# Source columns copied on chip for two slots of every four pairs instead of one, with semaphores per slot, four peeled iterations and an early square-root activation

A Trainium2 kernel in raw Bass, reviewed for correctness before it was run.

## The reference

~~~python
import numpy as np
import jax
import jax.numpy as jnp
def _softmax(x, axis=-1):
    return jax.nn.softmax(x, axis=axis)
def _gelu(x):
    return jax.nn.gelu(x, approximate=True)
def _silu(x):
    return jax.nn.silu(x)
def _sigmoid(x):
    return jax.nn.sigmoid(x)
def _layernorm(x, axis=-1, eps=1e-05):
    m = jnp.mean(x, axis=axis, keepdims=True)
    v = jnp.var(x, axis=axis, keepdims=True)
    return (x - m) / jnp.sqrt(v + eps)
def _scatter_add(tgt, idx, src, axis=0):
    return tgt.at[idx].add(src)
def _segment_sum(src, seg, n):
    return jax.ops.segment_sum(src, seg, n)
kernel_name = 'mk_gnn_resnorm_d1_gnn_r8_6c7342'
def setup_inputs(seed: int=0):
    np.random.seed(seed)
    _w = jnp.asarray
    def _rec_inputs():
        import jax
        import jax.numpy as jnp
        _gk = jax.random.key(seed)
        x = -0.0005121 + 1.001 * jax.random.normal(jax.random.fold_in(_gk, 1), (12500, 64), jnp.float32)
        _s = jax.random.randint(jax.random.fold_in(_gk, 2), (100000,), 0, 12500, jnp.int32)
        _d = jax.random.randint(jax.random.fold_in(_gk, 3), (100000,), 0, 12500, jnp.int32)
        _loop = jnp.arange(12500, dtype=jnp.int32)
        src = jnp.concatenate([_s, _d, _loop])
        dst = jnp.concatenate([_d, _s, _loop])
        _o = jnp.argsort(dst, stable=True)
        src = src[_o]
        dst = dst[_o]
        edge_attr_32 = 0.000216709 + 1.00012 * jax.random.normal(jax.random.fold_in(_gk, 12), (212500, 32), jnp.float32)
        return (x, src, dst, edge_attr_32)
    x, src, dst, edge_attr_32 = _rec_inputs()
    def _L0_gnn_setup():
        import jax, jax.numpy as jnp
        import numpy as np
        N_NODES = 6250
        N_EDGES = 100000
        D_NODE = 64
        D_EDGE = 32
        D_HID = 128
        def _mlp(x, W1, b1, W2, b2):
            return jax.nn.relu(x @ W1 + b1) @ W2 + b2
        key = jax.random.key(seed)
        ks = jax.random.split(key, 12)
        inp = {'nodes': jax.random.normal(ks[0], (N_NODES, D_NODE), dtype=jnp.float32), 'row': jax.random.randint(ks[1], (N_EDGES,), 0, N_NODES, dtype=jnp.int32), 'col': jax.random.randint(ks[2], (N_EDGES,), 0, N_NODES, dtype=jnp.int32), 'edge_features': jax.random.normal(ks[3], (N_EDGES, D_EDGE), dtype=jnp.float32)}
        d_in_msg = 2 * D_NODE + D_EDGE
        inp['mW1'] = jax.random.normal(ks[4], (d_in_msg, D_HID), dtype=jnp.float32) / np.sqrt(d_in_msg)
        inp['mb1'] = jnp.zeros((D_HID,), dtype=jnp.float32)
        inp['mW2'] = jax.random.normal(ks[5], (D_HID, D_NODE), dtype=jnp.float32) / np.sqrt(D_HID)
        inp['mb2'] = jnp.zeros((D_NODE,), dtype=jnp.float32)
        d_in_upd = 2 * D_NODE
        inp['uW1'] = jax.random.normal(ks[6], (d_in_upd, D_HID), dtype=jnp.float32) / np.sqrt(d_in_upd)
        inp['ub1'] = jnp.zeros((D_HID,), dtype=jnp.float32)
        inp['uW2'] = jax.random.normal(ks[7], (D_HID, D_NODE), dtype=jnp.float32) / np.sqrt(D_HID)
        inp['ub2'] = jnp.zeros((D_NODE,), dtype=jnp.float32)
        return inp
    _L0_gnn_all = _L0_gnn_setup()
    _L0_gnn_in = {k: v for k, v in _L0_gnn_all.items() if k in ('mW1', 'mb1', 'mW2', 'mb2', 'uW1', 'ub1', 'uW2', 'ub2')}
    del _L0_gnn_all
    return {'x': x, 'src': src, 'dst': dst, 'edge_attr_32': edge_attr_32, 'L0_gnn_mW1': _L0_gnn_in['mW1'], 'L0_gnn_mb1': _L0_gnn_in['mb1'], 'L0_gnn_mW2': _L0_gnn_in['mW2'], 'L0_gnn_mb2': _L0_gnn_in['mb2'], 'L0_gnn_uW1': _L0_gnn_in['uW1'], 'L0_gnn_ub1': _L0_gnn_in['ub1'], 'L0_gnn_uW2': _L0_gnn_in['uW2'], 'L0_gnn_ub2': _L0_gnn_in['ub2']}
def reference(x, src, dst, edge_attr_32, L0_gnn_mW1, L0_gnn_mb1, L0_gnn_mW2, L0_gnn_mb2, L0_gnn_uW1, L0_gnn_ub1, L0_gnn_uW2, L0_gnn_ub2):
    import jax
    import jax.numpy as jnp
    def _L0_gnn_ref(nodes, row, col, edge_features, mW1, mb1, mW2, mb2, uW1, ub1, uW2, ub2):
        import jax, jax.numpy as jnp
        import numpy as np
        N_NODES = 6250
        N_EDGES = 100000
        D_NODE = 64
        D_EDGE = 32
        D_HID = 128
        def _mlp(x, W1, b1, W2, b2):
            return jax.nn.relu(x @ W1 + b1) @ W2 + b2
        msg_in = jnp.concatenate([nodes[row], nodes[col], edge_features], axis=-1)
        messages = _mlp(msg_in, mW1, mb1, mW2, mb2)
        aggregated = jax.ops.segment_sum(messages, col, num_segments=nodes.shape[0])
        upd_in = jnp.concatenate([nodes, aggregated], axis=-1)
        return _mlp(upd_in, uW1, ub1, uW2, ub2)
    x = _layernorm(x + _L0_gnn_ref(x, src, dst, edge_attr_32, L0_gnn_mW1, L0_gnn_mb1, L0_gnn_mW2, L0_gnn_mb2, L0_gnn_uW1, L0_gnn_ub1, L0_gnn_uW2, L0_gnn_ub2), axis=-1)
    return x
_drawn_inputs = setup_inputs
def setup_inputs(seed=0):
    import zlib
    import numpy as np
    out = dict(_drawn_inputs(seed))
    spreads = {'L0_gnn_mb1': (0.0, 0.1),
     'L0_gnn_mb2': (0.0, 0.1),
     'L0_gnn_ub1': (0.0, 0.437),
     'L0_gnn_ub2': (0.0, 0.358)}
    factors = {}
    for name, (base, spread) in spreads.items():
        noise = np.random.default_rng([zlib.crc32(name.encode()), seed]).standard_normal(out[name].shape)
        drawn = base * np.exp(spread * noise) if base else spread * noise
        out[name] = jnp.asarray(drawn.astype(out[name].dtype))
    for name, factor in factors.items():
        out[name] = (out[name] * factor).astype(out[name].dtype)
    return out
~~~

## The kernel before

This version passed the check below.

Parts that the change does not touch are left out, as marked.

~~~python
from contextlib import ExitStack
import concourse.bass as bass
from concourse import mybir
F32 = mybir.dt.float32
I32 = mybir.dt.int32
ALU = mybir.AluOpType
ACT = mybir.ActivationFunctionType
AX_X = mybir.AxisListType.X
P = 128
N, E = 12500, 212500
D, DE, H = 64, 32, 128
EPS = 1e-5
TILES = 4
GE = TILES * P
PT = 2 * TILES
PW = PT * P
NG = -(-E // GE)
PAIRS = -(-E // PW)
SLOTS = 4
ITERS = PAIRS // SLOTS
LAST_PAIR = PAIRS - 1
LAST_COUNT = E - LAST_PAIR * PW
TAIL = LAST_COUNT - GE
ET = -(-E // P)
WIN = P - DE
WMAX = N - WIN
NC = 256
NP = NC // 2
CHUNKS = N // NC
LAST = (N - CHUNKS * NC) // 2
LAG = 6
ENDS = CHUNKS + 1 - (ITERS - LAG)
NEAR_END = PAIRS - 3
XC = PT * P
XN = N // XC
XLAST = (N - XN * XC) // 4
XL = 2
TABLE = [(q, P if q < XN else XLAST) for q in range(XN + 1)]
RAW = 6
FIRST = RAW + 1
PREP = 3
DFIRST = 6 * SLOTS
SI, SR = LAST_PAIR // 3, 3
ZEROS_ACT = (1, 3)
ZEROS_DVE = (0, 2, 4, 5, 6)
Q_FITS = 7
Q_WEIGHTS = 8
Q_DST = 4
Q_PAIRS = 8
X_AFTER = {0: 3, 1: 4, 3: 5, 5: 6}
CLEAR = 4096
AHEAD, UPD, Y, CENTER, SQUARES, SCALE, STORE, PUT = -1, 0, 1, 2, 3, 4, 5, 6
STAGES = ((AHEAD, UPD), (Y,), (CENTER, SQUARES), (SCALE, PUT))
COL_K = SLOTS - 1
COL_TILE = PT - 1
COL_STEPS = 3
COLS_ACT, COLS_DVE = 24, 18
COLS_DVE_LAST = P - COL_STEPS * COLS_ACT - (COL_STEPS - 1) * COLS_DVE
GR = H + 1
SUM_ROWS = -(-(N + P) // P) * P
assert 0 < COLS_DVE_LAST <= 32 and RAW <= SLOTS + COL_K and LAST_PAIR % SLOTS == COL_K
assert SLOTS < RAW < 2 * SLOTS and sorted(ZEROS_ACT + ZEROS_DVE) == list(range(-(-(XN + 1) // XL)))
assert PAIRS == SLOTS * ITERS == SI * SR + 1 and 0 < TAIL < P and LAST <= NP == P and len(STAGES) == SLOTS
assert N == 2 * (CHUNKS * NP + LAST) and N == 4 * (XN * 2 * P + XLAST) and ENDS == 3
def gnn_kernel(nc, x, xT, srcT, dst, dstT, edgeT, mW1, mb1, mW2T, mb2, uW1, ub1, uW2, ub2, out):
    table_src = nc.dram_tensor("table_src", (N, H), F32, kind="Internal").ap()
    table_dst = nc.dram_tensor("table_dst", (N, H), F32, kind="Internal").ap()
    sums_d = nc.dram_tensor("sums_d", (SUM_ROWS, GR), F32, kind="Internal").ap()
    with ExitStack() as ctx:
        def sb(name, shape, dt=F32):
            return ctx.enter_context(nc.sbuf_tensor(name, shape, dt))
        def pb(name, shape):
            return ctx.enter_context(nc.psum_tensor(name, shape, F32))
        def sem(name):
            return ctx.enter_context(nc.semaphore(name))
# ... lines 76 to 84 left out
        gath = sb("gath", [P, SLOTS, PW])
        onehot = sb("onehot", [P, SLOTS, PT * WIN])
        lhs = sb("lhs", [P, SLOTS, PW])
        rhs = sb("rhs", [P, SLOTS, H])
        xwin = sb("xwin", [D + 1, SLOTS, WIN])
        hid = sb("hid", [P, SLOTS, PW])
        deg = sb("deg", [P, SLOTS])
        place = sb("place", [P, PAIRS])
        lane = sb("lane", [P, 1])
        col_src = sb("col_src", [1, P], I32)
        col_x = sb("col_x", [D, P])
        ident = sb("ident", [P, P])
        iota = sb("iota", [P, WIN])
        ones = sb("ones", [P, P])
        w_src = sb("w_src", [P, H])
        w_dst = sb("w_dst", [D + 1, H])
        mw2t = sb("mw2t", [D, H])
        mb2c = sb("mb2c", [D, D + 1])
        uw1b = sb("uw1b", [D, H])
        w_agg = sb("w_agg", [H, H])
# ... lines 105 to 182 left out
        raw_turned = sem("raw_turned")
        raw_copied = sem("raw_copied")
        raw_pre = sem("raw_pre")
        dst_b_in = [sem(f"dst_b_in{i}") for i in range(SLOTS)]
        edge_in = [sem(f"edge_in{i}") for i in range(SLOTS)]
        win_in = [sem(f"win_in{i}") for i in range(SLOTS)]
        first_wins = sem("first_wins")
        pe_steps = sem("pe_steps")
        rhs_made = sem("rhs_made")
        col_src_in = sem("col_src_in")
        cols_act = sem("cols_act")
        cols_dve = sem("cols_dve")
        col_zero = sem("col_zero")
        gathered = [sem(f"gathered{i}") for i in range(SLOTS)]
        gathered_tail = sem("gathered_tail")
        onehot_made = sem("onehot_made")
        lhs_made = sem("lhs_made")
        hsum_made = sem("hsum_made")
        hid_made = sem("hid_made")
        added = sem("added")
        xrow_in = [sem(f"xrow_in{i}") for i in range(ENDS)]
# ... lines 204 to 234 left out
        block = ctx.enter_context(nc.Block())
        def after(eng, s, value):
            if not isinstance(value, int) or value > 0:
                eng.wait_ge(s, value)
        def let(eng):
            eng.sem_inc(passed, 1)
        def cols(start, count):
            return slice(start, start + count) if isinstance(start, int) else bass.ds(start, count)
        def pair(it, k, back=0):
            it, k = it + (k - back) // SLOTS, (k - back) % SLOTS
            p = it * SLOTS + k
            return None if isinstance(p, int) and not 0 <= p < PAIRS else (p, it, k)
        def is_last(p):
            return isinstance(p, int) and p == LAST_PAIR
        def hot(k, j, m):
# ... lines 250 to 256 left out
            return [(first + j, m) for first, t, m in parts(p) for j in range(t)]
        def count_of(p):
            return LAST_COUNT if is_last(p) else PW
        def steps_for_pre(p):
            return 0 if isinstance(p, int) and p < 0 else p + 2 if is_raw(p) else p
        def steps_for_sum(p):
            return 0 if isinstance(p, int) and p < 0 else p + 3
        def steps_for_window(p):
            return p - 2
        def pairs(eng, step, node, tail, peeled=2):
            for it in range(peeled):
                for k in range(SLOTS):
                    step(it, k)
            with eng.Fori(peeled, LAG) as it:
                for k in range(SLOTS):
                    step(it, k)
            def both(it, c):
                for k in range(SLOTS):
                    step(it, k)
# ... lines 276 to 308 left out
            end(2, SQUARES)
            end(2, SCALE)
            end(2, PUT)
        def is_raw(p):
            return isinstance(p, int) and p < RAW
        def raw(r, j):
            return hid[:, r, j * D:(j + 1) * D] if r < SLOTS else raw_x[:, r - SLOTS, j, :]
        def got(it, k, t):
            first = (RAW + (k - RAW) % SLOTS) // SLOTS
            return (it - first) * (16 * (COL_TILE if k == COL_K else PT)) + 16 * t
        def has_cols(p, k):
            return k == COL_K and not is_raw(p) and not is_last(p)
        def cols_for(it, k):
            at, part = (it + 1, 0) if k == COL_K else (it, k + 1)
            return (at, part) if part < COL_STEPS and not (isinstance(at, int) and not 0 < at < ITERS - 1) else None
        def col_share(part, dve):
            if not dve:
                return part * COLS_ACT, COLS_ACT
            return COL_STEPS * COLS_ACT + part * COLS_DVE, COLS_DVE if part < COL_STEPS - 1 else COLS_DVE_LAST
        def copy_cols(eng, copy, regs, it, part, dve, done):
            at, count = col_share(part, dve)
            if isinstance(it, int) and (it, part) == (1, 0):
                for s in x_in:
                    eng.wait_ge(s, 16)
            eng.wait_ge(col_src_in, it * 16)
            if part == 0 and not (isinstance(it, int) and it == 1):
                eng.wait_ge(pe_steps, steps_for_pre((it - 1) * SLOTS + COL_K))
            let(eng)
            eng.load(regs[0:count], col_src[0:1, at:at + count])
            for i in range(count):
                src = eng.snap(regs[i], min_val=0, max_val=N - 1)
                ins = copy(col_x[:, at + i:at + i + 1], xdeg[0:D, bass.ds(src, 1)])
            ins.then_inc(done, 1)
        def src_by_tile(p, k, j, m):
            ap = idx_all[0:m, p * PT + j:p * PT + j + 1] if isinstance(p, int) else idx[0:m, k, j:j + 1]
            return bass.IndirectOffsetOnAxis(ap=ap, axis=0)
        HALVES = (slice(0, DFIRST * PT), slice(DFIRST * PT, NG * TILES))
        def free(c, slot):
            return c - slot if isinstance(c, int) else c
        def all_nodes(eng, node):
            for k in range(UPD, STORE + 1):
                node(0, k, NP)
# ... lines 351 to 353 left out
            for k in range(UPD, STORE + 1):
                node(CHUNKS, k, LAST)
        def tiles(eng, tile):
            tile(0, P)
            with eng.Fori(1, ET - 1) as t:
                tile(t, P)
            tile(ET - 1, E - (ET - 1) * P)
        def blocks(eng, part):
            part(0, P)
            with eng.Fori(1, N // P) as b:
                part(b, P)
            part(N // P, N % P)
        def stored(eng, phase):
            for k in range(SLOTS):
                eng.wait_ge(rows_stored[phase][k], 16 * sum(q % SLOTS == k for q, _ in TABLE))
        def load_x(eng, i):
            at = slice(i * XL * XC, min((i + 1) * XL * XC, N))
            eng.dma_start(xdeg[0:D, at], xT[:, at]).then_inc(x_in[i], 16)
        def store_rows(eng, phase, q, m):
            eng.wait_ge(rows_out[phase], q + 1)
            if m == P:
                to = (table_src, table_dst)[phase][q * XC:(q + 1) * XC, :].rearrange("(j p) h -> p j h", j=PT)
# ... lines 376 to 381 left out
        def _(sp):
# ... lines 383 to 391 left out
            def load_window(p, it, k):
                if isinstance(p, int) and SLOTS <= p < SLOTS + PREP:
                    sp.wait_ge(first_wins, 1)
                elif not (isinstance(p, int) and p < SLOTS):
                    sp.wait_ge(pe_steps, steps_for_window(p - SLOTS))
                start = sp.value_load(start_i[0:1, cols(p, 1)], min_val=0, max_val=WMAX)
                sp.dma_start(xwin[0:D, k, :], xT[:, bass.ds(start, WIN)]).then_inc(win_in[k], 16)
            sp.dma_start(idx_all[:, 0:FIRST * PT], srcT[:, 0:FIRST * PT]).then_inc(idx_first_in, 16)
            load_x(sp, 0)
            load_x(sp, 1)
# ... lines 402 to 406 left out
            for q, m in TABLE:
# ... lines 408 to 412 left out
                if q == Q_PAIRS:
# ... lines 414 to 417 left out
                    load_window(PREP, 0, PREP)
                    sp.dma_start(idx_all[:, FIRST * PT:], srcT[:, FIRST * PT:]).then_inc(idx_rest_in, 16)
            sp.wait_ge(fits_ready, 1)
            fit = sp.value_load(fits[0:1, 0:1], min_val=0, max_val=1)
            def step(it, k):
                if isinstance(it, int) and (it, k) == (0, 1):
                    load_dst(1)
                if pair(it, k, -SLOTS):
                    load_window(*pair(it, k, -SLOTS))
                if pair(it, k, -PREP):
                    load_pair(*pair(it, k, -PREP))
                if k == COL_K and not (isinstance(it, int) and it == ITERS - 1):
                    after(sp, cols_act, it * COL_STEPS)
                    after(sp, cols_dve, it * COL_STEPS)
                    of = srcT[:, cols((it + 1) * (SLOTS * PT) + COL_K * PT + COL_TILE, 1)].rearrange("p a -> a p")
                    sp.dma_start(col_src[:, :], of, allow_slow_non_contiguous=True).then_inc(col_src_in, 16)
            def node(c, k, m, i=0):
                if k in (STORE, AHEAD):
                    if i == 0:
                        after(sp, y_made, free(c, i))
                    sp.dma_start(xrow[0:m, i, :, :], x[cols(c * NC, 2 * m), :].rearrange("(p j) f -> p j f", j=2)).then_inc(xrow_in[i], 16)
            with sp.If(fit == 1):
                pairs(sp, step, node, lambda i: None)
                for i in range(ENDS):
                    sp.wait_ge(out_stored[i], 16 if i else 16 * (ITERS - LAG + 1))
            with sp.Else():
                for p in range(PREP):
# ... lines 445 to 453 left out
                sp.dma_start(sums_d.rearrange("(r p) g -> p r g", p=P),
                             g_new.rearrange("p (a g) -> p a g", a=1).broadcast_to([P, SUM_ROWS // P, GR])).then_inc(g_cleared, 16)
                def load(t, m):
                    if isinstance(t, int) and t == 0:
                        sp.wait_ge(idx_first_in, 16)
# ... lines 459 to 461 left out
                    let(sp)
                    sp.dma_start(g_isrc[0:m, :], srcT[0:m, cols(t, 1)], allow_slow_non_contiguous=True).then_inc(g_isrc_in, 16)
                    sp.dma_start(g_idst[0:m, :], dstT[0:m, cols(t, 1)], allow_slow_non_contiguous=True).then_inc(g_idst_in, 16)
                    sp.dma_start(g_e[:, 0:m], edgeT[:, cols(t * P, m)]).then_inc(g_e_in, 16)
                tiles(sp, load)
                sp.wait_ge(g_put, 16 * ET)
                def back(b, m):
                    after(sp, g_turn, b)
                    sp.dma_start(g_old[0:m, :], sums_d[cols(b * P, m), :]).then_inc(g_back, 16)
                blocks(sp, back)
                all_nodes(sp, node)
                sp.wait_ge(out_stored[0], 16 * (CHUNKS + 1))
        @block.gpsimd
        def _(pool):
            def then(n, ins):
                ins.then_inc(consts, 1)
                pool.wait_ge(consts, n)
            then(1, nc.gpsimd.memset(ones[:, :], 1.0))
            then(2, nc.gpsimd.memset(ident[:, :], 1.0))
# ... lines 481 to 491 left out
            then(10, nc.gpsimd.memset(bound[:, NEAR_END:PAIRS], float(NC * CHUNKS)))
            pool.wait_ge(idx_first_in, 16)
            for r in range(RAW):
                for j in range(PT):
                    pool.indirect_dma_start(raw(r, j), None, x, src_by_tile(r, r % SLOTS, j, P)).then_inc(raw_got[r], 16)
            pool.wait_ge(fits_ready, 1)
            fit = pool.value_load(fits[0:1, 0:1], min_val=0, max_val=1)
            stored(pool, 0)
            def step(it, k):
                p, it, k = pair(it, k)
                if is_raw(p):
                    return
                if not (isinstance(p, int) and p < RAW + SLOTS):
                    pool.wait_ge(hsum_made, p - SLOTS + 1)
                if not isinstance(p, int):
                    pool.wait_ge(idx_made, p - 3 * SLOTS + 2)
                let(pool)
                for j, m in tiles_of(p):
                    if j == COL_TILE and has_cols(p, k):
                        break
                    to = gathered_tail if m == TAIL else gathered[k]
                    pool.indirect_dma_start(gath[0:m, k, j * H:(j + 1) * H], None, table_src, src_by_tile(p, k, j, m)).then_inc(to, 16)
            with pool.If(fit == 1):
                pool.wait_ge(idx_rest_in, 16)
                pairs(pool, step, lambda *chunk: None, lambda i: None, peeled=3)
            with pool.Else():
                stored(pool, 1)
                pool.wait_ge(lhs_made, 2)
                for p in range(PREP):
                    pool.wait_ge(edge_in[p], 16)
                    pool.wait_ge(dst_b_in[p], 16)
                nc.gpsimd.memset(g_less, 1.0).then_inc(memsets, 1)
                pool.wait_ge(memsets, 1)
                nc.gpsimd.affine_select(out=g_less, in_=g_less, compare_op=ALU.is_gt, fill=0.0, base=0,
                                        pattern=[[-1, P]], channel_multiplier=1).then_inc(g_consts, 1)
                nc.gpsimd.iota(g_spare, [[0, 1]], base=N, channel_multiplier=1,
                               allow_small_or_imprecise_dtypes=True).then_inc(g_consts, 1)
                pool.wait_ge(g_cleared, 16)
                def tile(t, m):
                    pool.wait_ge(g_isrc_in, t * 16 + 16)
                    pool.wait_ge(g_idst_in, t * 16 + 16)
                    after(pool, g_put, t * 16)
                    let(pool)
                    for got, table, ix, done in ((g_src, table_src, g_isrc, g_src_got), (g_dst, table_dst, g_idst, g_dst_got),
                                                 (g_old, sums_d, g_idst, g_old_got)):
                        pool.indirect_dma_start(got[0:m, :], None, table,
                                                bass.IndirectOffsetOnAxis(ap=ix[0:m, :], axis=0)).then_inc(done, 16)
                    pool.wait_ge(g_done, t + 1)
                    let(pool)
                    pool.indirect_dma_start(sums_d, bass.IndirectOffsetOnAxis(ap=g_iout[0:m, :], axis=0),
                                            g_new[0:m, :], None).then_inc(g_put, 16)
                tiles(pool, tile)
        @block.tensor
        def _(pe):
# ... lines 546 to 560 left out
            def make_rows(phase, q, m):
# ... lines 562 to 565 left out
                for j in range(PT if m == P else 4):
                    of = slice(q * XC + j * P, q * XC + (j + 1) * P) if m == P else slice(q * XC + j, q * XC + 4 * m, 4)
                    mm = nc.tensor.matmul(ps_pre[q % 2][0:m, j * H:(j + 1) * H], xdeg[0:kk, of], w[0:kk, :], start=True, stop=True)
                mm.then_inc(rows_made, 1)
            for q, m in TABLE:
                make_rows(0, q, m)
                if q == Q_FITS:
# ... lines 573 to 578 left out
                    nc.tensor.matmul(ps_sum[0][:, SI * SR:PAIRS], ones[0:1, :], low_x[:, :],
                                     start=True, stop=True).then_inc(bad_summed, 1)
                if q == Q_WEIGHTS:
                    pe.wait_ge(node_w_in, 16 * 7)
                    nc.tensor.matmul(ps_node[:, 0:H], mw2t[:, :], uw1b[:, :], start=True, stop=True)
                    nc.tensor.matmul(ps_node[0:D + 1, H:2 * H], mb2c[:, :], uw1b[:, :], start=True, stop=True).then_inc(node_w, 1)
            pe.wait_ge(fits_ready, 1)
            fit = pe.value_load(fits[0:1, 0:1], min_val=0, max_val=1)
            def pre(p, it, k):
# ... lines 588 to 591 left out
                if is_raw(p):
                    pe.wait_ge(raw_copied, p + 1)
                    pe.wait_ge(raw_zero, 1)
                    for j in range(PT):
                        nc.tensor.matmul(to[:, j * H:(j + 1) * H], lhs[:, k, j * P:(j + 1) * P], rhs[:, k, :], start=True, stop=False)
                        mm = nc.tensor.matmul(to[:, j * H:(j + 1) * H], raw_t[:, j * P:(j + 1) * P], w_src[:, :], start=False, stop=True)
                    mm.then_inc(raw_pre, 1)
                    return
                pe.wait_ge(hsum_made, p - 1)
                for j, m in tiles_of(p):
                    by_cols = j == COL_TILE and has_cols(p, k)
                    mm = nc.tensor.matmul(to[0:m, j * H:(j + 1) * H], lhs[:, k, j * P:j * P + m], rhs[:, k, :], start=True,
                                          stop=not by_cols)
                    if by_cols:
                        pe.wait_ge(cols_act, it * COL_STEPS)
                        pe.wait_ge(cols_dve, it * COL_STEPS)
                        mm = nc.tensor.matmul(to[:, j * H:(j + 1) * H], col_x[:, :], w_src[0:D, :], start=False, stop=True)
                return mm
            def summing(p, it, k, part):
                bank = ps_sum[k % 2]
                first, t, m = parts(p)[part]
                pe.wait_ge(hid_made, p + 1 + part)
                pe.wait_ge(onehot_made, p + 1)
                if first == 0:
                    after(pe, added, 2 * (p - 1))
                    pe.wait_ge(rhs_made, min(p + SLOTS, PAIRS) if isinstance(p, int) else p + SLOTS)
# ... lines 618 to 623 left out
                return mm
            def step(it, k):
                before = pair(it, k, 1)
                if before and is_raw(before[0]):
# ... lines 628 to 634 left out
                if pair(it, k, -PREP):
                    done = window(*pair(it, k, -PREP))
                done.then_inc(pe_steps, 1)
            def tail(i):
                if i == 0:
                    summing(*pair(ITERS, 0, 2), 0).then_inc(pe_steps, 1)
                if i == 2:
                    summing(*pair(ITERS, 0, 1), 0)
                if i == 4:
                    summing(*pair(ITERS, 0, 1), 1).then_inc(pe_steps, 1)
            def node(c, k, m, i=0, general=False):
                bank = ps_ends[i]
# ... lines 647 to 660 left out
                if k == Y:
                    pe.wait_ge(upd_made, c + 1)
                    for j in range(2):
                        to = bank[0:m, 2 * P + j * D:2 * P + (j + 1) * D]
                        nc.tensor.matmul(to, upd[:, i, j:2 * m:2], uw2[:, :], start=True, stop=False)
                        mm = nc.tensor.matmul(to, ones[0:1, 0:m], ub2r[:, 0:D], start=False, stop=True)
                    mm.then_inc(y_pre, 1)
            with pe.If(fit == 1):
                pe.wait_ge(w_dst_in, 32)
                for p in range(PREP):
                    mm = window(p, 0, p)
                mm.then_inc(first_wins, 1)
                pe.wait_ge(rows_out[0], len(TABLE))
                pairs(pe, step, node, tail)
            with pe.Else():
                pe.wait_ge(rows_out[0], len(TABLE))
                pe.wait_ge(w_dst_in, 32)
                for q, m in TABLE:
                    make_rows(1, q, m)
                def tile(t, m):
                    pe.wait_ge(g_e_in, t * 16 + 16)
                    pe.wait_ge(g_col, t + 1)
                    nc.tensor.matmul(ps_pre[0][0:m, 0:H], g_e[:, 0:m], g_w, start=True, stop=True)
                    nc.tensor.transpose(ps_turn[0][0:m, 0:m], g_col_b[0:m, 0:m], ident[0:m, 0:m]).then_inc(g_mm, 1)
                    pe.wait_ge(g_ready, t + 1)
                    nc.tensor.matmul(ps_sum[0][0:m, 0:GR], g_same[0:m, 0:m], g_h[0:m, :], start=True, stop=True).then_inc(g_comb, 1)
                tiles(pe, tile)
                def part(b, m):
                    pe.wait_ge(g_back, b * 16 + 16)
                    after(pe, g_copied, 2 * b)
                    nc.tensor.transpose(ps_turn[0][:, 0:m], g_old[0:m, 0:H], ident[0:m, 0:m])
                    nc.tensor.transpose(ps_turn[1][0:D + 1, 0:m], g_old[0:m, GR - D - 1:GR], ident[0:m, 0:m]).then_inc(g_turn, 1)
                blocks(pe, part)
                all_nodes(pe, lambda c, k, m: node(c, k, m, 0, True))
        @block.scalar
        def _(act):
            act.dma_start(w_src[0:D, :], mW1[0:D, :]).then_inc(weights_in, 16)
            act.wait_ge(consts, 1)
            def zeros(i):
                to = xdeg[D:P, i * XL * XC:min((i + 1) * XL * XC, N)]
                nc.scalar.activation(to, ones[D:P, 0:1].broadcast_to([P - D, to.shape[1]]), ACT.Copy, scale=0.0).then_inc(xdeg_zero_act, 1)
            edge_w = mW1[2 * D:, :].rearrange("p (a h) -> p a h", a=1).broadcast_to([DE, SLOTS, H])
            small = [(rhs[WIN:P, :, :], edge_w, edge_w_in)] + [(to, a, node_w_in) for to, a in (
                (mw2t[:, :], mW2T), (mb2c[:, D:D + 1], mb2), (uw1b[:, :], uW1[D:, :]), (w_x[0:D, :], uW1[0:D, :]),
                (ub1c[:, :], ub1), (uw2[:, :], uW2), (ub2r[:, :], ub2))]
            load_x(act, 2)
            for to, of, done in small:
                act.dma_start(to, of).then_inc(done, 16)
            for i in ZEROS_ACT:
                zeros(i)
            def copy_raw(p):
                act.wait_ge(raw_turned, p + 1)
                after(act, raw_pre, p)
                nc.scalar.copy(raw_t[0:D, :], ps_pre[p % 2][0:D, :]).then_inc(raw_copied, 1)
            def copy_window(p, it, k):
                act.wait_ge(first_wins, 1) if isinstance(p, int) and p < PREP else act.wait_ge(pe_steps, steps_for_window(p))
                after(act, added, 2 * (p - SLOTS))
                nc.scalar.copy(rhs[0:WIN, k, :], win(p, k)).then_inc(rhs_made, 1)
            def copy_rows(q, m):
                act.wait_ge(rows_made, q + 1)
                after(act, rows_stored[0][q % SLOTS], q // SLOTS * 16)
                width = XC if m == P else 4 * H
                nc.scalar.copy(rows[0][0:m, q % SLOTS, 0:width], ps_pre[q % 2][0:m, 0:width]).then_inc(rows_out[0], 1)
            for q, m in TABLE:
                copy_rows(q, m)
                if q in X_AFTER:
                    load_x(act, X_AFTER[q])
                if q == Q_WEIGHTS:
                    act.wait_ge(node_w, 1)
                    nc.scalar.copy(w_agg[:, :], ps_node[:, 0:H]).then_inc(node_w_out, 1)
                    nc.scalar.copy(w_x[D:D + 1, :], ps_node[D:D + 1, H:2 * H]).then_inc(node_w_out, 1)
            act.wait_ge(fits_ready, 1)
            fit = act.value_load(fits[0:1, 0:1], min_val=0, max_val=1)
            col_regs = [act.alloc_register(f"act_col{i}") for i in range(COLS_ACT)]
            def relu_raw(p):
                after(act, pe_steps, steps_for_sum(p - SLOTS))
                act.wait_ge(raw_pre, p + 1)
                nc.scalar.activation(hid[:, p % SLOTS, :], ps_pre[p % 2][:, :], ACT.Relu).then_inc(hid_made, 1)
                act.wait_ge(hid_made, p + 1)
                act.sem_inc(hsum_made, 1)
            def relu(p, it, k, part):
                first, t, m = parts(p)[part]
                act.wait_ge(hsum_made, p + 1 + part)
                h = hid[0:m, k, first * H:(first + t) * H]
                nc.scalar.activation(h, h, ACT.Relu).then_inc(hid_made, 1)
            def step(it, k):
                before = pair(it, k, 1)
                if before and is_raw(before[0]):
                    copy_raw(before[0])
                    relu_raw(before[0])
                elif before:
                    relu(*before, 0)
                if pair(it, k, 1 - PREP) and not (isinstance(it, int) and pair(it, k, 1 - PREP)[0] < PREP):
                    copy_window(*pair(it, k, 1 - PREP))
                if cols_for(it, k):
                    copy_cols(act, nc.scalar.copy, col_regs, *cols_for(it, k), False, cols_act)
            def tail(i):
                if i in (1, 3):
                    relu(*pair(ITERS, 0, 1), i // 2)
            def node(c, k, m, i=0):
                if k == UPD:
                    act.wait_ge(upd_pre, c + 1)
                    after(act, y_pre, free(c, i))
                    nc.scalar.activation(upd[:, i, 0:2 * m], ps_ends[i][:, 0:2 * m], ACT.Relu, bias=ub1c[:, 0:1]).then_inc(upd_made, 1)
                if k == SQUARES:
# ... lines 766 to 781 left out
            with act.Else():
                for q, m in TABLE:
                    store_rows(act, 1, q, m)
                def part(b, m):
                    act.wait_ge(g_turn, b + 1)
                    at = cols(b * P, m)
                    nc.scalar.copy(agg[:, at], ps_turn[0][:, 0:m]).then_inc(g_copied, 1)
                    nc.scalar.copy(xdeg[D:D + 1, at], ps_turn[1][D:D + 1, 0:m]).then_inc(g_copied, 1)
                act.wait_ge(cleared, 2)
                blocks(act, part)
                all_nodes(act, node)
        @block.vector
        def _(dve):
# ... lines 795 to 833 left out
            def relative(half):
# ... lines 835 to 837 left out
                nc.vector.tensor_copy(dst_rel[:, at], dst_i[:, at]).then_inc(dst_made, 1)
                dve.wait_ge(dst_made, 2 * half + 1)
                by_group = dst_rel[:, at].rearrange("p (s t) -> p s t", t=PT)
                count = groups_of.stop - groups_of.start
                starts = start_b[:, groups_of].rearrange("p (s a) -> p s a", a=1)
                nc.vector.tensor_tensor(by_group, by_group, starts.broadcast_to([P, count, PT]), ALU.subtract).then_inc(dst_made, 1)
                dve.wait_ge(dst_made, 2 * half + 2)
            relative(0)
            link(nc.vector.tensor_scalar(place[:, :], start_b[:, :], lane[:, 0:1], None, ALU.add))
            link(nc.vector.tensor_copy(ps_iota[:, 0:WIN], iota[:, :]))
            dve.sem_inc(starts_ready, 1)
            def onehots(p, it, k):
                after(dve, pe_steps, steps_for_sum(p - SLOTS))
                for first, t, m in parts(p):
# ... lines 852 to 854 left out
                    ins = nc.vector.tensor_tensor(to, nums.broadcast_to([m, t, WIN]), at.broadcast_to([m, t, WIN]), ALU.is_equal)
                ins.then_inc(onehot_made, 1)
            def turned(p, it, k):
                count = count_of(p)
# ... lines 859 to 865 left out
                onehots(p, 0, p)
            nc.vector.memset(agg[:, CLEAR:N], 0.0).then_inc(cleared, 1)
            dve.wait_ge(fits_ready, 1)
            fit = dve.value_load(fits[0:1, 0:1], min_val=0, max_val=1)
            def add_gathered(p, it, k, part):
                first, t, m = parts(p)[part]
                if isinstance(p, int) and p == RAW:
                    dve.wait_ge(hsum_made, RAW)
                dve.wait_ge(pe_steps, steps_for_pre(p))
                by_cols = has_cols(p, k)
                dve.wait_ge(gathered_tail, 16) if part else dve.wait_ge(gathered[k], got(it, k, COL_TILE if by_cols else t))
                if by_cols and isinstance(it, int) and it == 1:
                    dve.wait_ge(col_zero, 1)
                at = slice(first * H, (first + t) * H)
                nc.vector.tensor_tensor(hid[0:m, k, at], ps_pre[k % 2][0:m, at], gath[0:m, k, at], ALU.add).then_inc(hsum_made, 1)
            ends = {}
            col_regs = [dve.alloc_register(f"dve_col{i}") for i in range(max(COLS_DVE, COLS_DVE_LAST))]
            def copy_idx(p, it, k):
                nc.vector.tensor_copy(idx[:, k, :], idx_all[:, cols(p * PT, PT)]).then_inc(idx_made, 1)
            def add_sums(p, it, k):
                dve.wait_ge(pe_steps, steps_for_sum(p))
                after(dve, added, 2 * p)
                if isinstance(p, int) and p in ends:
                    start = ends[p]
                else:
                    start = dve.value_load(start_i[0:1, cols(p, 1)], min_val=0, max_val=WMAX)
                at = bass.ds(start, WIN)
                nc.vector.tensor_tensor(agg[:, at], agg[:, at], ps_sum[k % 2][:, 0:WIN], ALU.add).then_inc(added, 1)
                nc.vector.tensor_tensor(xdeg[D:D + 1, at], xdeg[D:D + 1, at], ps_sum[k % 2][D:D + 1, P:P + WIN],
                                        ALU.add).then_inc(added, 1)
            def step(it, k):
                if isinstance(it, int) and (it, k) == (1, 0):
                    relative(1)
                    dve.wait_ge(idx_rest_in, 16)
                if isinstance(it, int) and (it, k) == (ITERS - 1, 0):
                    ends[LAST_PAIR] = dve.value_load(start_i[0:1, LAST_PAIR:PAIRS], min_val=0, max_val=WMAX)
                before = pair(it, k, 1)
                if before and not is_raw(before[0]):
                    add_gathered(*before, 0)
                ahead = pair(it, k, 1 - SLOTS)
                if ahead and not (isinstance(it, int) and (ahead[0] < 3 * SLOTS or it == ITERS - 1)):
                    copy_idx(*ahead)
                if not (isinstance(it, int) and pair(it, k)[0] < 2):
                    onehots(*pair(it, k))
                after_this = pair(it, k, -1)
                if after_this and not (isinstance(it, int) and after_this[0] < 2):
                    turned(*after_this)
                if pair(it, k, 3):
                    add_sums(*pair(it, k, 3))
                if isinstance(it, int) and (it, k) == (1, 1):
                    dve.wait_ge(rows_stored[0][COL_K], 16 * sum(q % SLOTS == COL_K for q, _ in TABLE))
                    nc.vector.memset(gath[:, COL_K, COL_TILE * H:PW], 0.0).then_inc(col_zero, 1)
                if cols_for(it, k):
                    copy_cols(dve, nc.vector.tensor_copy, col_regs, *cols_for(it, k), True, cols_dve)
            def tail(i):
                if i == 0:
                    add_sums(*pair(ITERS, 0, 3))
                if i == 1:
                    add_gathered(*pair(ITERS, 0, 1), 0)
                if i == 2:
                    add_sums(*pair(ITERS, 0, 2))
                if i == 3:
                    add_gathered(*pair(ITERS, 0, 1), 1)
                if i == 5:
                    add_sums(*pair(ITERS, 0, 1))
            def node(c, k, m, i=0):
                whole = [m, 2, D]
                if k == CENTER:
# ... lines 934 to 996 left out
def kernel(**inputs):
# ... lines 998 to 1013 left out
    for name, a in zip(names, laid):
        a = _np.ascontiguousarray(a)
        arrays[f"in_{name}_dram"] = a
        args.append(nc.dram_tensor(f"in_{name}_dram", a.shape, _mybir.dt.from_np(a.dtype), kind="ExternalInput").ap())
    args.append(nc.dram_tensor("out_0_dram", (N, D), F32, kind="ExternalOutput").ap())
# ... lines 1019 to 1022 left out
~~~

## The change

The indirect gathers issued from GpSimd are costly, so the last tile of slots 1 and 3 now takes its source rows from `xdeg` columns copied by ScalarE and VectorE, followed by one more accumulating matmul. Each engine copies 32 columns in every step, which spreads the work evenly over the four steps of an iteration. The scheme starts at iteration 3, and all engines peel four iterations so that the earlier, fully gathered pairs are known at build time. A square root on `eps` at the start of the ScalarE stream brings in its activation table before the main work.

~~~diff
--- before.py
+++ after.py
@@ -50,16 +50,16 @@
 X_AFTER = {0: 3, 1: 4, 3: 5, 5: 6}
 CLEAR = 4096
 AHEAD, UPD, Y, CENTER, SQUARES, SCALE, STORE, PUT = -1, 0, 1, 2, 3, 4, 5, 6
 STAGES = ((AHEAD, UPD), (Y,), (CENTER, SQUARES), (SCALE, PUT))
-COL_K = SLOTS - 1
+PEELED = 4
+COL_K = (1, 3)
+COL_FIRST = 3
 COL_TILE = PT - 1
-COL_STEPS = 3
-COLS_ACT, COLS_DVE = 24, 18
-COLS_DVE_LAST = P - COL_STEPS * COLS_ACT - (COL_STEPS - 1) * COLS_DVE
+COL_HALF = P // 4
 GR = H + 1
 SUM_ROWS = -(-(N + P) // P) * P
-assert 0 < COLS_DVE_LAST <= 32 and RAW <= SLOTS + COL_K and LAST_PAIR % SLOTS == COL_K
+assert RAW <= SLOTS * COL_FIRST and COL_FIRST < PEELED <= LAG and LAST_PAIR % SLOTS == COL_K[1]
 assert SLOTS < RAW < 2 * SLOTS and sorted(ZEROS_ACT + ZEROS_DVE) == list(range(-(-(XN + 1) // XL)))
 assert PAIRS == SLOTS * ITERS == SI * SR + 1 and 0 < TAIL < P and LAST <= NP == P and len(STAGES) == SLOTS
 assert N == 2 * (CHUNKS * NP + LAST) and N == 4 * (XN * 2 * P + XLAST) and ENDS == 3
 def gnn_kernel(nc, x, xT, srcT, dst, dstT, edgeT, mW1, mb1, mW2T, mb2, uW1, ub1, uW2, ub2, out):
@@ -90,10 +90,11 @@
         hid = sb("hid", [P, SLOTS, PW])
         deg = sb("deg", [P, SLOTS])
         place = sb("place", [P, PAIRS])
         lane = sb("lane", [P, 1])
-        col_src = sb("col_src", [1, P], I32)
-        col_x = sb("col_x", [D, P])
+        col_src = sb("col_src", [1, len(COL_K), P], I32)
+        col_x = sb("col_x", [D, len(COL_K), P])
+        root = sb("root", [P, 1])
         ident = sb("ident", [P, P])
         iota = sb("iota", [P, WIN])
         ones = sb("ones", [P, P])
         w_src = sb("w_src", [P, H])
@@ -188,11 +189,11 @@
         win_in = [sem(f"win_in{i}") for i in range(SLOTS)]
         first_wins = sem("first_wins")
         pe_steps = sem("pe_steps")
         rhs_made = sem("rhs_made")
-        col_src_in = sem("col_src_in")
-        cols_act = sem("cols_act")
-        cols_dve = sem("cols_dve")
+        col_src_in = [sem(f"col_src_in{i}") for i in range(len(COL_K))]
+        cols_act = [sem(f"cols_act{i}") for i in range(len(COL_K))]
+        cols_dve = [sem(f"cols_dve{i}") for i in range(len(COL_K))]
         col_zero = sem("col_zero")
         gathered = [sem(f"gathered{i}") for i in range(SLOTS)]
         gathered_tail = sem("gathered_tail")
         onehot_made = sem("onehot_made")
@@ -262,9 +263,9 @@
         def steps_for_sum(p):
             return 0 if isinstance(p, int) and p < 0 else p + 3
         def steps_for_window(p):
             return p - 2
-        def pairs(eng, step, node, tail, peeled=2):
+        def pairs(eng, step, node, tail, peeled=PEELED):
             for it in range(peeled):
                 for k in range(SLOTS):
                     step(it, k)
             with eng.Fori(peeled, LAG) as it:
@@ -314,32 +315,31 @@
         def raw(r, j):
             return hid[:, r, j * D:(j + 1) * D] if r < SLOTS else raw_x[:, r - SLOTS, j, :]
         def got(it, k, t):
             first = (RAW + (k - RAW) % SLOTS) // SLOTS
-            return (it - first) * (16 * (COL_TILE if k == COL_K else PT)) + 16 * t
-        def has_cols(p, k):
-            return k == COL_K and not is_raw(p) and not is_last(p)
+            if k in COL_K and not (isinstance(it, int) and it < COL_FIRST):
+                return (it - COL_FIRST) * (16 * COL_TILE) + (COL_FIRST - first) * (16 * PT) + 16 * t
+            return (it - first) * (16 * PT) + 16 * t
+        def has_cols(it, k):
+            return k in COL_K and not (isinstance(it, int) and (it < COL_FIRST or (it, k) == (ITERS - 1, COL_K[1])))
         def cols_for(it, k):
-            at, part = (it + 1, 0) if k == COL_K else (it, k + 1)
-            return (at, part) if part < COL_STEPS and not (isinstance(at, int) and not 0 < at < ITERS - 1) else None
-        def col_share(part, dve):
-            if not dve:
-                return part * COLS_ACT, COLS_ACT
-            return COL_STEPS * COLS_ACT + part * COLS_DVE, COLS_DVE if part < COL_STEPS - 1 else COLS_DVE_LAST
-        def copy_cols(eng, copy, regs, it, part, dve, done):
-            at, count = col_share(part, dve)
-            if isinstance(it, int) and (it, part) == (1, 0):
-                for s in x_in:
-                    eng.wait_ge(s, 16)
-            eng.wait_ge(col_src_in, it * 16)
-            if part == 0 and not (isinstance(it, int) and it == 1):
-                eng.wait_ge(pe_steps, steps_for_pre((it - 1) * SLOTS + COL_K))
+            at = it if k == 0 else it + 1
+            return None if isinstance(at, int) and not COL_FIRST <= at < ITERS - (k == 0) else (at, 1 - k % 2)
+        def cols_done(it):
+            return (it - COL_FIRST + 1) * 2
+        def copy_cols(eng, copy, regs, it, k, first, done):
+            at, half = cols_for(it, k)
+            i = 1 if k in (0, 3) else 0
+            eng.wait_ge(col_src_in[i], (at - COL_FIRST + 1) * 16)
+            if half == 0 and not (isinstance(at, int) and at == COL_FIRST):
+                eng.wait_ge(pe_steps, steps_for_pre((at - 1) * SLOTS + COL_K[i]))
             let(eng)
-            eng.load(regs[0:count], col_src[0:1, at:at + count])
-            for i in range(count):
-                src = eng.snap(regs[i], min_val=0, max_val=N - 1)
-                ins = copy(col_x[:, at + i:at + i + 1], xdeg[0:D, bass.ds(src, 1)])
-            ins.then_inc(done, 1)
+            start = first + half * COL_HALF
+            eng.load(regs, col_src[0:1, i, start:start + COL_HALF])
+            for n in range(COL_HALF):
+                src = eng.snap(regs[n], min_val=0, max_val=N - 1)
+                ins = copy(col_x[:, i, start + n:start + n + 1], xdeg[0:D, bass.ds(src, 1)])
+            ins.then_inc(done[i], 1)
         def src_by_tile(p, k, j, m):
             ap = idx_all[0:m, p * PT + j:p * PT + j + 1] if isinstance(p, int) else idx[0:m, k, j:j + 1]
             return bass.IndirectOffsetOnAxis(ap=ap, axis=0)
         HALVES = (slice(0, DFIRST * PT), slice(DFIRST * PT, NG * TILES))
@@ -425,13 +425,15 @@
                 if pair(it, k, -SLOTS):
                     load_window(*pair(it, k, -SLOTS))
                 if pair(it, k, -PREP):
                     load_pair(*pair(it, k, -PREP))
-                if k == COL_K and not (isinstance(it, int) and it == ITERS - 1):
-                    after(sp, cols_act, it * COL_STEPS)
-                    after(sp, cols_dve, it * COL_STEPS)
-                    of = srcT[:, cols((it + 1) * (SLOTS * PT) + COL_K * PT + COL_TILE, 1)].rearrange("p a -> a p")
-                    sp.dma_start(col_src[:, :], of, allow_slow_non_contiguous=True).then_inc(col_src_in, 16)
+                if k in (0, 2) and not (isinstance(it, int) and not COL_FIRST <= it + 1 < ITERS):
+                    i = k // 2
+                    if not (isinstance(it, int) and it + 1 == COL_FIRST):
+                        sp.wait_ge(cols_act[i], cols_done(it))
+                        sp.wait_ge(cols_dve[i], cols_done(it))
+                    of = srcT[:, cols((it + 1) * (SLOTS * PT) + COL_K[i] * PT + COL_TILE, 1)].rearrange("p a -> a p")
+                    sp.dma_start(col_src[:, i, :], of, allow_slow_non_contiguous=True).then_inc(col_src_in[i], 16)
             def node(c, k, m, i=0):
                 if k in (STORE, AHEAD):
                     if i == 0:
                         after(sp, y_made, free(c, i))
@@ -503,18 +505,18 @@
                     return
                 if not (isinstance(p, int) and p < RAW + SLOTS):
                     pool.wait_ge(hsum_made, p - SLOTS + 1)
                 if not isinstance(p, int):
-                    pool.wait_ge(idx_made, p - 3 * SLOTS + 2)
+                    pool.wait_ge(idx_made, p - PEELED * SLOTS + 1)
                 let(pool)
                 for j, m in tiles_of(p):
-                    if j == COL_TILE and has_cols(p, k):
+                    if j == COL_TILE and has_cols(it, k):
                         break
                     to = gathered_tail if m == TAIL else gathered[k]
                     pool.indirect_dma_start(gath[0:m, k, j * H:(j + 1) * H], None, table_src, src_by_tile(p, k, j, m)).then_inc(to, 16)
             with pool.If(fit == 1):
                 pool.wait_ge(idx_rest_in, 16)
-                pairs(pool, step, lambda *chunk: None, lambda i: None, peeled=3)
+                pairs(pool, step, lambda *chunk: None, lambda i: None)
             with pool.Else():
                 stored(pool, 1)
                 pool.wait_ge(lhs_made, 2)
                 for p in range(PREP):
@@ -598,15 +600,16 @@
                     mm.then_inc(raw_pre, 1)
                     return
                 pe.wait_ge(hsum_made, p - 1)
                 for j, m in tiles_of(p):
-                    by_cols = j == COL_TILE and has_cols(p, k)
+                    by_cols = j == COL_TILE and has_cols(it, k)
                     mm = nc.tensor.matmul(to[0:m, j * H:(j + 1) * H], lhs[:, k, j * P:j * P + m], rhs[:, k, :], start=True,
                                           stop=not by_cols)
                     if by_cols:
-                        pe.wait_ge(cols_act, it * COL_STEPS)
-                        pe.wait_ge(cols_dve, it * COL_STEPS)
-                        mm = nc.tensor.matmul(to[:, j * H:(j + 1) * H], col_x[:, :], w_src[0:D, :], start=False, stop=True)
+                        i = COL_K.index(k)
+                        pe.wait_ge(cols_act[i], cols_done(it))
+                        pe.wait_ge(cols_dve[i], cols_done(it))
+                        mm = nc.tensor.matmul(to[:, j * H:(j + 1) * H], col_x[:, i, :], w_src[0:D, :], start=False, stop=True)
                 return mm
             def summing(p, it, k, part):
                 bank = ps_sum[k % 2]
                 first, t, m = parts(p)[part]
@@ -694,9 +697,10 @@
                 all_nodes(pe, lambda c, k, m: node(c, k, m, 0, True))
         @block.scalar
         def _(act):
             act.dma_start(w_src[0:D, :], mW1[0:D, :]).then_inc(weights_in, 16)
-            act.wait_ge(consts, 1)
+            act.wait_ge(consts, 7)
+            nc.scalar.activation(root[:, :], eps[:, :], ACT.Sqrt)
             def zeros(i):
                 to = xdeg[D:P, i * XL * XC:min((i + 1) * XL * XC, N)]
                 nc.scalar.activation(to, ones[D:P, 0:1].broadcast_to([P - D, to.shape[1]]), ACT.Copy, scale=0.0).then_inc(xdeg_zero_act, 1)
             edge_w = mW1[2 * D:, :].rearrange("p (a h) -> p a h", a=1).broadcast_to([DE, SLOTS, H])
@@ -730,9 +734,9 @@
                     nc.scalar.copy(w_agg[:, :], ps_node[:, 0:H]).then_inc(node_w_out, 1)
                     nc.scalar.copy(w_x[D:D + 1, :], ps_node[D:D + 1, H:2 * H]).then_inc(node_w_out, 1)
             act.wait_ge(fits_ready, 1)
             fit = act.value_load(fits[0:1, 0:1], min_val=0, max_val=1)
-            col_regs = [act.alloc_register(f"act_col{i}") for i in range(COLS_ACT)]
+            col_regs = [act.alloc_register(f"act_col{i}") for i in range(COL_HALF)]
             def relu_raw(p):
                 after(act, pe_steps, steps_for_sum(p - SLOTS))
                 act.wait_ge(raw_pre, p + 1)
                 nc.scalar.activation(hid[:, p % SLOTS, :], ps_pre[p % 2][:, :], ACT.Relu).then_inc(hid_made, 1)
@@ -752,9 +756,9 @@
                     relu(*before, 0)
                 if pair(it, k, 1 - PREP) and not (isinstance(it, int) and pair(it, k, 1 - PREP)[0] < PREP):
                     copy_window(*pair(it, k, 1 - PREP))
                 if cols_for(it, k):
-                    copy_cols(act, nc.scalar.copy, col_regs, *cols_for(it, k), False, cols_act)
+                    copy_cols(act, nc.scalar.copy, col_regs, it, k, 0, cols_act)
             def tail(i):
                 if i in (1, 3):
                     relu(*pair(ITERS, 0, 1), i // 2)
             def node(c, k, m, i=0):
@@ -871,16 +875,16 @@
                 first, t, m = parts(p)[part]
                 if isinstance(p, int) and p == RAW:
                     dve.wait_ge(hsum_made, RAW)
                 dve.wait_ge(pe_steps, steps_for_pre(p))
-                by_cols = has_cols(p, k)
+                by_cols = has_cols(it, k)
                 dve.wait_ge(gathered_tail, 16) if part else dve.wait_ge(gathered[k], got(it, k, COL_TILE if by_cols else t))
-                if by_cols and isinstance(it, int) and it == 1:
-                    dve.wait_ge(col_zero, 1)
+                if by_cols and isinstance(it, int) and it == COL_FIRST:
+                    dve.wait_ge(col_zero, len(COL_K))
                 at = slice(first * H, (first + t) * H)
                 nc.vector.tensor_tensor(hid[0:m, k, at], ps_pre[k % 2][0:m, at], gath[0:m, k, at], ALU.add).then_inc(hsum_made, 1)
             ends = {}
-            col_regs = [dve.alloc_register(f"dve_col{i}") for i in range(max(COLS_DVE, COLS_DVE_LAST))]
+            col_regs = [dve.alloc_register(f"dve_col{i}") for i in range(COL_HALF)]
             def copy_idx(p, it, k):
                 nc.vector.tensor_copy(idx[:, k, :], idx_all[:, cols(p * PT, PT)]).then_inc(idx_made, 1)
             def add_sums(p, it, k):
                 dve.wait_ge(pe_steps, steps_for_sum(p))
@@ -902,22 +906,23 @@
                 before = pair(it, k, 1)
                 if before and not is_raw(before[0]):
                     add_gathered(*before, 0)
                 ahead = pair(it, k, 1 - SLOTS)
-                if ahead and not (isinstance(it, int) and (ahead[0] < 3 * SLOTS or it == ITERS - 1)):
+                if ahead and not (isinstance(it, int) and (ahead[0] < PEELED * SLOTS or it == ITERS - 1)):
                     copy_idx(*ahead)
                 if not (isinstance(it, int) and pair(it, k)[0] < 2):
                     onehots(*pair(it, k))
                 after_this = pair(it, k, -1)
                 if after_this and not (isinstance(it, int) and after_this[0] < 2):
                     turned(*after_this)
                 if pair(it, k, 3):
                     add_sums(*pair(it, k, 3))
-                if isinstance(it, int) and (it, k) == (1, 1):
-                    dve.wait_ge(rows_stored[0][COL_K], 16 * sum(q % SLOTS == COL_K for q, _ in TABLE))
-                    nc.vector.memset(gath[:, COL_K, COL_TILE * H:PW], 0.0).then_inc(col_zero, 1)
+                if isinstance(it, int) and (it, k) == (COL_FIRST, 0):
+                    dve.wait_ge(hsum_made, COL_FIRST * SLOTS)
+                    for i in COL_K:
+                        nc.vector.memset(gath[:, i, COL_TILE * H:PW], 0.0).then_inc(col_zero, 1)
                 if cols_for(it, k):
-                    copy_cols(dve, nc.vector.tensor_copy, col_regs, *cols_for(it, k), True, cols_dve)
+                    copy_cols(dve, nc.vector.tensor_copy, col_regs, it, k, 2 * COL_HALF, cols_dve)
             def tail(i):
                 if i == 0:
                     add_sums(*pair(ITERS, 0, 3))
                 if i == 1:
~~~

## The check

The check is the build for the chip, then a run in the instruction-level simulator with its race detector on. The run must end, and the outputs must be finite and agree with the reference within bounds. The ways it can end:

A. it passes
B. a data race: two accesses to the same memory (SBUF, PSUM or DRAM) that nothing orders, a PSUM bank conflict among them
C. a semaphore race: a wait that different increments can meet, or an increment or clear that is not ordered with a wait and can change what the wait sees
D. deadlock or hang: instructions wait on each other for ever, whether the build finds the cycle, the simulator stops, or the run times out
E. NaN or inf turns up in an output or on the way
F. wrong values: finite, but they differ from the reference by more than the check allows
G. a read of memory that was never written or still holds another tile's data, or an access out of bounds
H. the build refuses the kernel: no space, an operand or instruction that the hardware rules do not allow, or a check of the builder such as low-precision accumulation
I. the chip stops the program with an error

## The review, before the run

**Column schedule.** `cols_for` gives slot 1 of iteration `it+1` its halves at steps (it,1) and (it,2). Slot 3 gets its halves at (it,3) and (it+1,0). `i = 1 if k in (0, 3) else 0` matches. ScalarE covers columns 0–63 and VectorE 64–127, so all 128 are written.

**`cols_act` / `cols_dve`.**
- Each half adds one, so iteration `at` ends at 2(at−2), which is `cols_done(at)`.
- PE does `pre(p)` in step p−1. For slot 1 that is (it,0), with copies finished at (it−1,2). For slot 3 it is (it,2), with copies finished at (it,0). Both are two steps behind.
- Slot 1 at iteration 51 needs 98, and iterations 3..51 give 49·2.
- Slot 3 at 51 is the last pair. One spare half is copied at (50,3), and nobody waits for its second half.

**`col_x` reuse.** Half 0 waits `steps_for_pre((at - 1) * SLOTS + COL_K[i])`. At step s this is pe_steps ≥ s. On VectorE `add_sums` already waits for that value, and on ScalarE `copy_window` does. No new cycle appears.

**`col_src` reuse.** SP loads slot 1 at (it,0) and slot 3 at (it,2), after both engines reach `cols_done(it)`. Those copies are two steps older. Each slot has its own semaphore, and its next load is gated, so two DMAs never share a count in flight. The 49 loads (it = 2..50) match the largest wait, 49·16. The spare load reads column 1663 of the padded index, as the old code also did.

**`gathered` counts.**
- Slot 1 starts gathering at it=2, slot 3 at it=1.
- For it ≥ 3, `got` gives 112(it−3) plus 128 or 256, plus 16t.
- The pool issues eight DMAs before iteration 3 and seven after it, so the counts agree.
- The last pair needs 48·112+256+64, which matches.
- Pair (3,3) is added in symbolic step (4,0), where `has_cols` is true, as it should be.

**Zeroed tile.** The memsets at (3,0) follow `hsum_made` ≥ 12, so pairs 9 and 11 have been gathered and read. Later gathers skip tile 7, and the last pair has only five tiles. The removed `rows_stored` wait is covered: the pool calls `stored(pool, 0)` before any gather that VectorE has since waited for. Pair (3,1) waits `col_zero` ≥ 2 before (3,3) needs it.

**Index staging.** VectorE copies `idx` from pair 16, at step 13, so pair p has count p−15. The pool waits `p - PEELED * SLOTS + 1`, which is equal. The old `+ 2` came from VectorE's symbolic loop starting at pair 11. Slot reuse follows the gathers that `add_gathered` has waited for.

**Removed `x_in` waits.** ScalarE has waited for all of `rows_made`. VectorE has waited for `pe_steps`, which PE increments only after every `make_rows(0, …)`. The loads are therefore ordered transitively, provided that `make_rows` waits on `x_in`. Those lines are hidden, but its matmuls read the same `xdeg` rows.

**Numerics and layout.** The column is `p*PT+7`, the same as the gather's. The added product is `col_x` against `w_src[0:D]`, accumulated with start=False directly after the start=True matmul of the same tile.

**Less certain.**
- `act.wait_ge(consts, 7)` must cover the `eps` memset, whose number is hidden. The Pool chain itself is serial, and nothing shown in it waits for ScalarE.
- SBUF grows by about 1 KiB per partition beside two 50 KB tensors and several of 16 KB. The Trainium skill's SBUF page leaves about 208 KiB usable.
- `col_regs` grows to 32 on both engines. The old assert already allowed 32 for one load.

Least trust: the hidden position of `eps` in the `consts` chain, together with the space and register budget.

Chances: A 0.75, B 0.06, C 0.02, D 0.04, E 0.01, F 0.03, G 0.02, H 0.06, I 0.01.

Forecast: A

## The result

The version passed the check. It also gave the right result on a Trainium2 chip.

## Why

The check ended with correct values and the race detector on, and a Trainium2 chip also gave the right result. What follows is read from the code. None of the slips named below was run.

**Column buffer, `col_x`.** Each slot now has its own part. In step s the first half of a slot's copies waits `eng.wait_ge(pe_steps, steps_for_pre((at - 1) * SLOTS + COL_K[i]))`, which comes to pe_steps ≥ s. PE reads that slot's previous columns in step s−1, so the overwrite follows the read. The second half follows on the same engine. In the other direction PE waits `cols_done(it)`. Slot 1 has its 98 halves over iterations 3..51. Slot 3 needs at most 96, at iteration 50.

**Index row, `col_src`.** SP reloads a slot only after both engines reach `cols_done(it)`. No wait shown keeps the slot 3 load from being issued while the slot 1 load is still in flight. The Trainium skill's page on DMA says that two transfers in flight on one semaphore can satisfy a wait before the earlier one has landed. `col_src_in = [sem(f"col_src_in{i}") for i in range(len(COL_K))]` keeps the counts apart. One shared semaphore could have opened that gap.

**Gather counts.** `got` must match eight gathers per trip before iteration 3 and seven from there on.
- Slot 1 begins at iteration 2. At iteration 3 it needs 128 + 112 = 240, which is what the Pool engine has issued.
- Slot 3 begins at iteration 1. Its last pair needs 48·112 + 256 + 64, and the short tile counts on `gathered_tail`.

Keeping the old formula, with seven per trip from the start, would have made slot 1's wait too small by 16 at iteration 3. VectorE could then have read a tile still in flight.

**Index staging.** VectorE first copies indices for pair 16, in step 13, so pair p needs count p−15. The Pool engine waits `p - PEELED * SLOTS + 1`, the same number. Had the old line `p - 3 * SLOTS + 2` stayed, pair 16 would have needed count 6. After step 16 VectorE has made only 4. In step 17 `add_gathered` for pair 16 stands before `copy_idx`. VectorE would have waited there for a gather that the Pool engine issues only after its own wait for count 6, and neither could move.

**Zeroed tile.** `dve.wait_ge(hsum_made, COL_FIRST * SLOTS)` puts both memsets after the reads of pairs 9 and 11. From pairs 13 and 15 on, the gathers of these two slots break off at `COL_TILE`, and the last pair has only five tiles, so no later gather writes the tile. Pair 13's add waits for `col_zero` to reach 2. Pair 15's add comes later on the same engine.

**Accumulation.** The columns' product follows the `start=True` matmul of the same tile directly, with `start=False, stop=True`.

**Not settled.** No output shows which branch of `fit == 1` ran. The column scheme's instructions lie wholly in the true branch. Of the changed instructions, the early square root and its wait on `consts` come before it. The position of `eps` in the `consts` chain, and the waits in `make_rows` that replace the removed `x_in` waits, are consistent with the pass but not shown. Whether the change saves time is not shown either.

## On a chip

Nothing printed here shows how the simulator treats a result read by the next instruction on the same engine. The Trainium skill's VectorE page reports stale reads on silicon between consecutive VectorE instructions with no semaphore between them. The code puts the `col_zero` wait between the memsets and the first add that reads the tile, and the reported chip run was right. That run speaks only for its own inputs and timing.

## The review in hindsight

The forecast was right. The steps that decided it were the numeric ones: "The pool issues eight DMAs before iteration 3 and seven after it, so the counts agree" and "VectorE copies `idx` from pair 16, at step 13, so pair p has count p−15". Both compare increments with waits at the boundary between the old and the new scheme, where a leftover constant would have shown. The slot schedule was also worked per slot, including the spare half copied at (50,3).

There is one real gap. The review never says that nearly all of the changed code runs only when `fit == 1`, so a pass vouches for it only if that branch was taken. The removed `x_in` waits were rightly accepted with a stated condition.

## What to carry to other kernels

When a change moves the trip at which a scheme starts, recompute every wait whose constant encodes the old start, at the first new trip, the first symbolic trip and the last trip. When one staging buffer becomes two, give each buffer its own semaphore if loads into both can be in flight, and check that two loads in flight count on one semaphore only where the wait takes their total. For each wait that is removed, name the wait, ahead of the access it protected, that now implies it.
